# A change to a kernel

A Trainium2 kernel in Tile. Each change is traced through the code before it is run; then its result is given, and at the end why.

## The reference

~~~python
import numpy as np
import jax
import jax.numpy as jnp
def _softmax(x, axis=-1):
    return jax.nn.softmax(x, axis=axis)
def _gelu(x):
    return jax.nn.gelu(x, approximate=True)
def _silu(x):
    return jax.nn.silu(x)
def _sigmoid(x):
    return jax.nn.sigmoid(x)
def _layernorm(x, axis=-1, eps=1e-5):
    m = jnp.mean(x, axis=axis, keepdims=True)
    v = jnp.var(x, axis=axis, keepdims=True)
    return (x - m) / jnp.sqrt(v + eps)
def _scatter_add(tgt, idx, src, axis=0):
    return tgt.at[idx].add(src)
def _segment_sum(src, seg, n):
    return jax.ops.segment_sum(src, seg, n)
kernel_name = 'mk_rec_standalone_d1_rec_730d6a'
def setup_inputs(seed: int = 0):
    np.random.seed(seed)
    _w = jnp.asarray
    def _rec_inputs():
        import jax
        import jax.numpy as jnp
        _rk = jax.random.key(seed)
        r_x = 7.22013e-05 + 1.00017 * jax.random.normal(jax.random.fold_in(_rk, 1), (4096, 32, 64), jnp.float32)
        return r_x
    r_x = _rec_inputs()
    def _L0_rec_setup():
        import jax, jax.numpy as jnp
        import numpy as np
        NUM_FIELDS = 32
        EMBED_DIM = 64
        BATCH = 4096
        key = jax.random.key(seed)
        kx, kw = jax.random.split(key)
        x = jax.random.normal(kx, (BATCH, NUM_FIELDS, EMBED_DIM), dtype=jnp.float32)
        std = float(np.sqrt(2.0 / (EMBED_DIM + EMBED_DIM)))
        W = jax.random.normal(kw, (EMBED_DIM, EMBED_DIM), dtype=jnp.float32) * std
        return {'x': x, 'W': W}
    _L0_rec_all = _L0_rec_setup()
    _L0_rec_in = {k: v for k, v in _L0_rec_all.items() if k in ('W', )}
    del _L0_rec_all
    return {
        "r_x": r_x,
        "L0_rec_W": _L0_rec_in["W"],
    }
def reference(r_x, L0_rec_W):
    import jax
    import jax.numpy as jnp
    def _L0_rec_ref(x, W):
        import jax, jax.numpy as jnp
        import numpy as np
        NUM_FIELDS = 32
        EMBED_DIM = 64
        BATCH = 4096
        vid = jnp.einsum('bfd,de->bfe', x, W)
        F_ = x.shape[1]
        idx_i, idx_j = jnp.triu_indices(F_, k=1)
        return x[:, idx_i, :] * vid[:, idx_j, :]
    y = _L0_rec_ref(r_x, L0_rec_W)
    return y
~~~

## The kernel

This version passes the check below.

~~~python
from bisect import bisect_right
from contextlib import ExitStack
from itertools import accumulate
import concourse.bass as bass
from concourse import mybir
F32 = mybir.dt.float32
ALU = mybir.AluOpType
P = 128
C = 128
UNITS = 445
GROUPS = [
    [[0], [1, 2, 3], [5, 4]],
    [[6, 7, 8, 9, 10]],
    [[15, 14, 13, 12, 11]],
]
CUTS = [[None, [(0, 38), (38, 64)]], [(0, 127), (127, 134), (134, 160)], [(33, 160), (26, 33), (0, 26)]]
XPLACE = [317, 349, 381, 413, 32, 0, 285, 317, 349, 381, 413, 128, 96, 64, 32, 0]
SLOTS = [
    (96, 221), (120, 80), (116, 200, 21), (100, 64, 16), (92, 164, 36), (92, 256), (127, 96, 68),
    (124, 223, 33), (125, 64), (120, 191), (64, 311), (112, 79), (124, 224), (108, 64),
    (120, 176, 48), (112, 301), (120, 64), (112, 205), (120, 320), (112, 93), (127, 205), (121, 64),
    (96, 189), (120, 48), (116, 168, 21), (100, 32), (104, 132, 36), (48, 236), (124, 16),
    (127, 157, 79), (109, 0, 16), (120, 109, 48), (88, 229), (127, 16, 93), (127, 160, 69),
    (114, 0, 16), (120, 114), (112, 237), (127, 0), (121, 128), (120, 261), (127, 1), (127, 128),
    (122, 259), (120, 176), (116, 297), (92, 160, 16), (88, 252, 45), (72, 341), (120, 160, 92),
    (120, 293, 48), (32, 413), (120, 173), (126, 319), (122, 144), (127, 287, 32), (119, 128, 16),
    (126, 247), (127, 96), (109, 223), (112, 333), (127, 158), (127, 285), (127, 64, 94),
    (127, 192, 93), (124, 320), (120, 48), (127, 190), (124, 317), (125, 158),
]
PAD = 24
PAD0 = 7
STARTS = [0, *accumulate(n for n, *_ in SLOTS)]
BREAKS = sorted({a + s for a, (_, _, *seams) in zip(STARTS, SLOTS) for s in seams} | set(STARTS))
def by_block():
    def within(lo):
        yield "step", lo, 2, 1, 0
        for k in range(2):
            yield "step", lo, 4, 2, k
        for i in (lo, lo + 8):
            yield "row", i + 4, i, 4, 4
        yield "row", lo + 8, lo, 8, 8
    yield from within(0)
    yield "row", 16, 0, 16, 16
    yield from within(16)
def products(blocks, at=0):
    for kind, a, b, c, d in blocks:
        if kind == "row":
            rows, n, i0, di, j0, dj = c, d, b, 0, a, 1
        else:
            rows, n, i0, di, j0, dj = 16 // b, c, a, b, a + c + d, b
        r = k = 0
        while r < rows:
            room = BREAKS[bisect_right(BREAKS, at)] - at
            if k or room < n:
                m, w = 1, min(n - k, room)
            else:
                m, w = min(rows - r, room // n), n
            yield at, m, w, i0 + r * di + k, di, j0 + r * dj, dj
            at += m * w
            if k + w == n:
                r, k = r + m, 0
            else:
                k += w
def pairs(blocks):
    for _, m, w, i, di, j, dj in products(blocks):
        for r in range(m):
            for k in range(w):
                yield i + r * di + k, j + r * dj
class Queue:
    def __init__(self, engine, behind):
        self.engine, self.behind, self.known = engine, behind, {}
    def learn(self, known):
        for sem, n in known.items():
            self.known[sem] = max(self.known.get(sem, 0), n)
    def waits(self, needs):
        out = []
        for sem, n in sorted(needs, key=lambda x: (x[0].num, -x[1])):
            if self.known.get(sem.num, 0) < n:
                self.learn({sem.num: n, **self.behind.get((sem.num, n), {})})
                out.append((sem, n))
        return out
    def note(self, sem, n):
        self.behind[sem.num, n] = {**self.known, sem.num: n}
    def issue(self, make, needs):
        needs = self.waits(needs)
        for sem, n in needs[:-1]:
            self.engine.wait_ge(sem, n)
        instruction = make()
        for sem, n in needs[-1:]:
            instruction.wait_op(sem, n, "sem-ge")
        return instruction
def overlap(a, b):
    return a[0] < b[1] and b[0] < a[1]
def pairwise_bilinear_kernel(nc, x0, x, out):
    NT = sum(len(tiles) for group in GROUPS for tiles in group)
    F = x0.shape[1] - 1 - PAD0
    D = P // 2
    NP = F * (F - 1) // 2
    BANK = 512 // C
    HALF = F // 2
    ctx = ExitStack()
    mem = ctx.enter_context(nc.sbuf_tensor([P, UNITS, C], F32))
    w2 = ctx.enter_context(nc.sbuf_tensor([P, P], F32))
    vid = ctx.enter_context(nc.psum_tensor([P, F, C], F32))
    made = nc.alloc_semaphore("made")
    free = nc.alloc_semaphore("free")
    there = nc.alloc_semaphore("there")
    behind = {}
    sp, dve = Queue(nc.sync, behind), Queue(nc.vector, behind)
    moved = []
    worked = []
    def transfer(out_, in_, units, reads, needs):
        sem = nc.alloc_semaphore(f"moved{len(moved)}")
        sp.issue(lambda: nc.sync.dma_start(out=out_, in_=in_), needs).then_inc(sem, 16)
        sp.note(sem, 16)
        moved.append((units, reads, sem))
        return sem
    def after(units):
        needs = [(s, 16) for u, reads, s in moved if reads and overlap(u, units)]
        last = max((n for spans, n in worked if any(overlap(units, s) for s in spans)), default=0)
        return needs + [(made, last)] * (last > 0)
    counts = {made: 0, free: 0}
    def work(make, spans, needs, tells):
        instruction = dve.issue(make, needs)
        instruction.then_inc(tells, 1)
        counts[tells] += 1
        worked.append((spans, counts[made] + (tells is free)))
        dve.note(tells, counts[tells])
    place = XPLACE[0]
    first = [
        transfer(
            mem[:, :, :].rearrange("p u c -> p (u c)")[:, place * C - D : (place + HALF) * C],
            x0.rearrange("p u c -> p (u c)")[:, C - D : (1 + HALF) * C],
            (place - 1, place + HALF), False, [],
        ),
        transfer(mem[:, place + HALF : place + F, :], x0[:, 1 + HALF : 1 + F, :], (place + HALF, place + F), False, []),
    ]
    work(lambda: nc.vector.memset(w2[:, :], 0.0), [], [], made)
    for half in (slice(0, D), slice(D, P)):
        work(
            lambda: nc.vector.tensor_copy(w2[half, half], mem[half, place - 1, C - D :]),
            [(place - 1, place)], [(first[0], 16), (made, 1)], made,
        )
    nc.vector.wait_ge(made, 3).then_inc(free, 2)
    owed = 0
    loads = {0: first}
    loaded = 1
    def load(tiles, cuts):
        nonlocal loaded
        place = XPLACE[tiles[0]]
        at = (loaded - 1) * F
        loaded += len(tiles)
        sems = []
        for lo, hi in cuts or [(0, len(tiles) * F)]:
            units = (place + lo, place + hi)
            sems.append(transfer(mem[:, units[0] : units[1], :], x[:, at + lo : at + hi, :], units, False, after(units)))
        for t in tiles:
            loads[t] = sems
        return sems
    hold = []
    groups, cuts = iter(GROUPS), iter(CUTS)
    for tiles, parts in zip(next(groups)[1:], next(cuts)):
        hold = load(tiles, parts)
    for t in range(NT):
        xs = (XPLACE[t], XPLACE[t] + F)
        xt = mem[:, xs[0] : xs[1], :]
        blocks = list(products(by_block(), t * NP))
        for k, (at, m, w, i, di, j, dj) in enumerate(blocks):
            slot = bisect_right(STARTS, at) - 1
            n = m * w
            begin, end = STARTS[slot], STARTS[slot + 1]
            size, home = SLOTS[slot][:2]
            units = (home + at - begin, home + at - begin + n)
            ot = mem[:, home : home + size, :]
            o = mem[:, units[0] : units[1], :]
            if m == 1:
                left = xt[:, i : i + w, :]
                right = vid[:, j : j + 1, :].to_broadcast([P, w, C])
            else:
                o = o.rearrange("p (m w) c -> p m w c", m=m)
                right = vid[:, j : j + (m - 1) * dj + 1 : dj, :].unsqueeze(2).to_broadcast([P, m, w, C])
                if di == 0:
                    left = xt[:, i : i + w, :].unsqueeze(1).to_broadcast([P, m, w, C])
                else:
                    left = xt.rearrange("p (m d) c -> p m d c", d=di)[:, i // di : i // di + m, i % di : i % di + w, :]
            top = j + (m - 1) * dj
            low = top < HALF
            later = blocks[k + 1 : k + 2]
            owed += not later or low and later[0][5] + (later[0][1] - 1) * later[0][6] >= HALF
            tells = free if owed and at + n < end else made
            owed -= tells is free
            work(
                lambda: nc.vector.tensor_tensor(o, left, right, ALU.mult),
                [units, (xs[0] + i, xs[0] + i + w + (m - 1) * di)],
                [(there, 2 * t + 2 - low), *after(units)],
                tells,
            )
            at += n
            if at == end:
                needs = [(made, counts[made])]
                if hold:
                    needs.append((hold[-2], 16))
                    hold = []
                transfer(out[:, begin:end, :], ot, (home, home + size), True, needs)
        if t + 2 == loaded < NT:
            (tiles,) = next(groups)
            hold = load(tiles, next(cuts))
    for sem, n in sp.waits([(sem, 16) for _, _, sem in moved]):
        nc.sync.wait_ge(sem, n)
    def half(xt, lo):
        nc.tensor.wait_ge(free, 1).then_inc(free, -1)
        for b in range(lo, lo + HALF, BANK):
            last = nc.tensor.matmul(vid[:, b : b + BANK, :], lhsT=w2[:, :], rhs=xt(b), start=True, stop=True)
        last.then_inc(there, 1)
    pe = Queue(nc.tensor, behind)
    runs = []
    for t in range(NT):
        step = XPLACE[t] - XPLACE[t - 1] if t else 0
        if runs and loads[t] is loads[runs[-1][0]] and (len(runs[-1]) == 1 or step == XPLACE[runs[-1][1]] - XPLACE[runs[-1][0]]):
            runs[-1].append(t)
        else:
            runs.append([t])
    for run in runs:
        base = XPLACE[run[0]]
        if run == [0]:
            for k, lo in enumerate((0, HALF)):
                nc.tensor.wait_ge(first[k], 16)
                half(lambda b: mem[:, base + b : base + b + BANK, :], lo)
            continue
        for s, n in pe.waits([(s, 16) for s in loads[run[0]]]):
            nc.tensor.wait_ge(s, n)
        if len(run) == 1:
            for lo in (0, HALF):
                half(lambda b: mem[:, base + b : base + b + BANK, :], lo)
            continue
        step = XPLACE[run[1]] - base
        with nc.Fori(0, len(run), engines=[mybir.EngineType.PE]) as i:
            for lo in (0, HALF):
                half(lambda b: mem[:, bass.ds(i * step + (base + b), BANK), :], lo)
    ctx.close()
_INS = ["r_x", "L0_rec_W"]
_OUTS = [((4096, 496, 64), "float32")]
def kernel(**inputs):
    import numpy as _np
    import concourse.bacc as _bacc
    from concourse import mybir as _mybir
    from concourse.bass_utils import run_bass_kernel_spmd as _run
    nc = _bacc.Bacc("TRN2", target_bir_lowering=False, num_devices=1, dynamic_dma_scratch_size=512)
    x = _np.asarray(inputs["r_x"])
    w = _np.asarray(inputs["L0_rec_W"])
    B, F, D = x.shape
    NT = B // (2 * C)
    x = x.reshape(2, NT, C, F, D).transpose(0, 4, 1, 3, 2).reshape(2 * D, NT, F, C)
    x = x[:, [t for group in GROUPS for tiles in group for t in tiles]]
    x0 = _np.pad(x[:, 0], ((0, 0), (1, PAD0), (0, 0)))
    x0[:, 0, C - D :] = _np.concatenate([w, w])
    x = _np.pad(x[:, 1:].reshape(2 * D, (NT - 1) * F, C), ((0, 0), (0, PAD), (0, 0)))
    arrays, args = {}, []
    for name, a in zip((_INS[0] + "_0", _INS[0]), (x0, x)):
        a = _np.ascontiguousarray(a)
        arrays[f"in_{name}_dram"] = a
        args.append(nc.dram_tensor(f"in_{name}_dram", a.shape, _mybir.dt.from_np(a.dtype), kind="ExternalInput").ap())
    for i, (shape, dtype) in enumerate(_OUTS):
        dt = _mybir.dt.from_np(_np.dtype(dtype))
        laid = (2 * D, NT * shape[1] + PAD, C)
        args.append(nc.dram_tensor(f"out_{i}_dram", laid, dt, kind="ExternalOutput").ap())
    pairwise_bilinear_kernel(nc, *args)
    r = _run(nc, [arrays], core_ids=[0])
    NP = _OUTS[0][0][1]
    got = r.results[0]["out_0_dram"][:, : NT * NP].reshape(2, D, NT, NP, C)
    place = {p: k for k, p in enumerate((i, j) for i in range(F) for j in range(i + 1, F))}
    res = _np.empty((2, NT, C, NP, D), _np.float32)
    for t in range(NT):
        order = [place[p] for p in pairs(by_block())]
        res[:, t][:, :, order] = got[:, :, t].transpose(0, 3, 2, 1)
    return res.reshape(_OUTS[0][0])
~~~

## The check

Each version is built for the chip and then run in the instruction-level simulator with its race detector on. The run must end, and the outputs must be finite and agree with the reference within bounds. A version can fail by a data race, a semaphore race, a deadlock, NaN or inf, wrong values, a read of memory that it has not written, or a refusal by the build. The simulator fills memory that was never written with NaN and refuses most reads of bytes that still belong to an earlier tile. Tile gives a tile its slot at its first write; tiles of one tag take their slots in the order in which the code first writes them, while other ready work may be reordered; a deadlock over slots is found when the kernel is built.

## Change 1, to the kernel above

~~~diff
--- before.py
+++ after.py
@@ -13,7 +13,7 @@
     [[6, 7, 8, 9, 10]],
     [[15, 14, 13, 12, 11]],
 ]
-CUTS = [[None, [(0, 38), (38, 64)]], [(0, 127), (127, 134), (134, 160)], [(33, 160), (26, 33), (0, 26)]]
+CUTS = [[None, None], [(0, 33), (33, 160)], [(127, 160), (0, 127)]]
 XPLACE = [317, 349, 381, 413, 32, 0, 285, 317, 349, 381, 413, 128, 96, 64, 32, 0]
 SLOTS = [
     (96, 221), (120, 80), (116, 200, 21), (100, 64, 16), (92, 164, 36), (92, 256), (127, 96, 68),
@@ -199,7 +199,7 @@
             if at == end:
                 needs = [(made, counts[made])]
                 if hold:
-                    needs.append((hold[-2], 16))
+                    needs.append((hold[-1], 1))
                     hold = []
                 transfer(out[:, begin:end, :], ot, (home, home + size), True, needs)
         if t + 2 == loaded < NT:
~~~

### Trace

1. Hunk one alters `CUTS`. Tiles [5, 4] load in one DMA instead of two, tiles 6–10 in two instead of three, and tiles 15–11 in two instead of three. It touches `mem` units 0–64, 285–445 and 0–160, and the `moved{n}` semaphores. Hunk two alters the throttle on the first store after a load group, from `(hold[-2], 16)` to `(hold[-1], 1)`.

2. Coverage of the cuts. `cuts or [(0, len(tiles) * F)]` turns None into (0, 96) for tiles 1–3 and (0, 64) for [5, 4]. Group two has place 285, so its pieces are units 285–318 and 318–445, which end at `UNITS = 445`. Group three has place 0, so its pieces are 127–160 and 0–127. Source offsets use the same `lo` and `hi`, so every unit of the old union is filled once from the same DRAM unit. The largest piece is 127 units, 127·512 = 65,024 bytes per partition, the same as the largest old piece and slot.

3. Does PE read a tile before all its pieces land? `loads[t] = sems` holds the whole list, and `pe.waits([(s, 16) for s in loads[run[0]]])` asks 16 of each. A wait is skipped only when `known` is already 16. Run [6..10] therefore waits for both pieces, and run [11..15] waits for both although the order is reversed. `loads[t] is loads[...]` still groups runs as [1,2,3], [4,5], [6..10] and [11..15], with steps 32, -32, 32 and -32.

4. Could the new count 1 poison `Queue.known`? On the throttled store, `learn({sem.num: 1, **behind.get((sem.num, 1), {})})` finds no entry, since `note` stores only count 16. SP then knows 1. The store's `note` passes that 1 on to DVE or to later SP work. A need of 16 compares 1 < 16 and still emits its wait, including in the final loop over `moved`. No full wait is elided.

5. Was the old 16 wait carrying a data order? The store reads `ot`, written by DVE, and waits `(made, counts[made])`. Its slot is not the held load's destination. For the first store, `SLOTS[0] = (96, 221)` is units 221–317, while the held load fills 0–64. DVE reads of a tile go through `there`, which follows PE's full wait. The throttle protects no bytes, so weakening it leaves none unordered.

6. Load over old contents: the group-two load is issued after t = 4, since `loaded` is 6. Each piece calls `after(units)`, which collects overlapping stores at 16 and the last `made` over its own span. Piece 318–445 covers tiles 1–3 and most of tile 0; their reads by DVE are in `worked`. Field 31 is never a left operand, but PE's read of it precedes the `there` that DVE awaited for that tile's later products, and those products' `made` lies in the same piece. Group three, after t = 9, has unit 31 and unit 63 (old tiles 5 and 4) both inside 0–127 with their neighbours. Unit 127 held only output by then, so its stores are awaited.

7. Index and hang checks. In group one `hold` is now one semaphore, so `hold[-1]` exists; later groups have two. The awaited load precedes the store on SP and depends on earlier stores and DVE work. A `made` target of counts + 1 comes from a slot still open; its next work needs only tile 5, already loaded, and stores issued earlier. The union's needs match the former ones, so no cycle appears.

8. Is a wait at 1 on a DMA semaphore legal and unambiguous? Each `moved` semaphore gets one `.then_inc(sem, 16)` from one DMA and is never reused or cleared. The Trainium skill says a partial value does not tell which bytes landed, and on HWDGE k engines each post +1. Nothing consumes bytes on this wait, so that warning costs no data. If the detector counts the engines' +1s as distinct increments, value 1 could be met by any of them; the printed lines show a single increment by 16 that alone can satisfy it.

9. Weighing: cuts, full waits and slot reuse remain covered. The riskiest new access is the `(hold[-1], 1)` wait, closed for data by `(made, counts[made])` and by PE's 16 waits. The remaining doubt is a semaphore-race report on the partial count; a pass is the likelier result.

Verdict before the run: it passes the check (chance of passing: 69 in 100).

### Result

The version failed with a semaphore race.

~~~text
SemaphoreRace: SP (I-68) waits for semaphore $106 moved3 >= 1, which can be met part-way through SP (I-60) (incremented it to 16): on hardware the wait may pass before all of it has landed.
~~~

## Trying a fix

The message says that SP's I-68 waits for `moved3 >= 1`, while I-60, also on SP, raises that semaphore to 16. `moved0` and `moved1` belong to `first`, `moved2` to tiles 1–3 and `moved3` to tiles [5, 4], whose single semaphore is left in `hold`. The first store appends `(hold[-1], 1)`, the line of hunk two that sets the fault off. By the Trainium skill's DMA page the 16 arrives as separate increments, so 1 can be met part-way; step 8's single increment misreads `.then_inc(sem, 16)`. A repair must ask for the full 16. Index -1 can stay: `hold[-2]` does not exist for a one-piece load. The same line serves both later groups, so one edit mends all three waits; the other printed waits on `moved` semaphores ask 16.

~~~diff
--- before.py
+++ after.py
@@ -200,5 +200,5 @@
                 needs = [(made, counts[made])]
                 if hold:
-                    needs.append((hold[-1], 1))
+                    needs.append((hold[-1], 16))
                     hold = []
                 transfer(out[:, begin:end, :], ot, (home, home + size), True, needs)
~~~

At 16 the wait can pass only after every increment of the load has arrived, in all three groups. SP issued that load earlier and its own waits have passed, so the longer wait closes no cycle. `known` then holds a true 16, whose elisions rest on a finished load. The new cuts keep full coverage and pieces of at most 127 units. What remains is an ordering fault in the recut loads that the first report hid, which looks unlikely. Chance of passing: 91 in 100.

The patched version passed the check.

The run confirms that waiting for the full 16 removes the semaphore race, and that the recut loads hide no second fault the check reports; the patched version was not run on a chip. The patch cures the fault at all three throttles, which share the one line. It gives up the early release: the store now waits for the whole last piece. The try's words that a repair must ask for the full 16 hold only while the wait is kept: the wait orders no data, and dropping it would leave no partial wait either.

## Why change 1 failed

A DMA's semaphore tells that all of its data has landed only at its full count, because a lower count can be met by some of its engines while others are still writing. The Trainium skill's DMA page gives this rule, and the message reports a wait that can pass in this way. Before the change the throttle asked for 16 on `hold[-2]`, so it could not pass part-way.

By the code an early pass would corrupt nothing: `(made, counts[made])` orders the store's data, and PE waits for 16 on every semaphore in `loads`.

The trace in hindsight. Step 8 went wrong. It cited the skill that engines post separate +1s, then closed with "the printed lines show a single increment by 16 that alone can satisfy it", which treats `.then_inc(sem, 16)` as atomic. The check lists a semaphore race among its failures without defining it, but the separate +1s beside a wait for 1 were reason enough to expect one. The check reported the wait although, by the code, it guards no bytes.

Step 9 kept the report as a "remaining doubt" but ranked it below a pass, although the target of 1 stands in the code whatever the schedule. Step 5 tested unit ranges for the first store alone; its finding that the throttle protects no data holds there, as does step 4's that no wait for 16 is elided. The patched version passed with the change's `CUTS` untouched, which bears out steps 2 and 6.

To carry over. When a change sets a wait on a DMA's semaphore to a count that falls inside a DMA's increment of 16 and not at its end, and the waiting engine does not already know that DMA complete, treat it as a semaphore race under this check, even where the wait orders no data.
